# A change to a kernel

A Trainium2 kernel in raw Bass. Each change is traced through the code before it is run; then its result is given, and at the end why.

## The inputs

The reference program's inputs, by name, type and shape:

~~~text
L0_attn_x: float32 [16, 256, 128]
L0_attn_gamma_in: float32 [128]
L0_attn_Wq: float32 [128, 1024]
L0_attn_Wk: float32 [128, 1024]
L0_attn_Wv: float32 [128, 1024]
L0_attn_gnn_w: float32 [2, 64, 64]
L0_attn_gnn_b: float32 [2, 64]
L0_attn_lin_w: float32 [64, 64]
L0_attn_lin_b: float32 [64]
L0_attn_Wo: float32 [1024, 128]
L0_attn_gamma_out: float32 [128]
L0_ffn_norm_weight: float32 [128]
L0_ffn_router_weight: float32 [8, 128]
L0_ffn_gate_up_weight: float32 [8, 704, 128]
L0_ffn_down_weight: float32 [8, 128, 352]
L0_ffn_residual_alpha: float32 []
~~~

## The kernel

This version passes the check below. Parts that the changes do not touch are left out, as marked.

~~~python
from contextlib import ExitStack
import concourse.bass as bass
from concourse import mybir
P = 128
BATCHES, TOKENS, DIM = 16, 256, 128
HEADS, DHEAD = 16, 64
PAIRS = HEADS // 2
TILES = TOKENS // P
HD = HEADS * DHEAD
ALL = BATCHES * TOKENS
EXPERTS, HID = 8, 352
SORTED = BATCHES - 2
# ... lines 13 to 16 left out
SIDE = TILES * CHOICES
ROOM = SORTED * TILES
STEPS = SORTED * SIDE + EXPERTS
# ... lines 20 to 22 left out
CLEAR = 8
CHUNKS = [(c, min(P, HID - c)) for c in range(0, HID, P)]
NC = len(CHUNKS)
# ... lines 26 to 35 left out
        self.sem, self.per = sem, per
    def wait(self, engine, turn, k):
        engine.wait_ge(self.sem, turn * self.per + k)
def build_program(nc, x, wq, wk, wv, wvT, gnn_w, gnn_b, lin_wT, lin_b, wo, gamma_in, gamma_out,
                  norm_w, routerT, guT, downT, alpha, slots, out):
    ctx = ExitStack()
    attn = ExitStack()
    def sb(name, shape, dt=f32, where=ctx):
        return where.enter_context(nc.sbuf_tensor(name, shape, dt))
    def sem(name):
        return ctx.enter_context(nc.semaphore(name))
    with ctx:
        bank = [ctx.enter_context(nc.psum_tensor(f"bank{i}", [P, 512], f32)) for i in range(8)]
        x_all = sb("x_all", [P, BATCHES * TILES, DIM])
        y_all = sb("y_all", [P, BATCHES * TILES, DIM])
        ident = sb("ident", [P, P])
        half = sb("half", [P, TILES])
# ... lines 53 to 58 stand in the diff
        gin = sb("gin", [P, 1])
        yb = sb("yb", [P, 1])
        yT = sb("yT", [P, TOKENS])
# ... lines 62 to 66 left out
        t4 = sb("t4", [P, TILES, DIM])
        z4 = sb("z4", [P, TILES, DIM])
        sq4 = sb("sq4", [P, TILES, DIM])
# ... lines 70 to 74 left out
        iot = sb("iot", [P, EXPERTS])
# ... lines 76 to 80 left out
        eq_bf = sb("eq_bf", [P, SIDE + 1, EXPERTS], bf16)
        zero = sb("zero", [P, CLEAR * DIM])
        comb = sb("comb", [P, BT, EXPERTS])
        before_bf = sb("before_bf", [P, P], bf16)
        ones_bf = sb("ones_bf", [P, P], bf16)
        first_row = sb("first_row", [P, EXPERTS])
        next_row = sb("next_row", [P, EXPERTS])
# ... lines 88 to 91 left out
        tile_from = sb("tile_from", [P, ROOM])
        step_no = sb("step_no", [P, STEPS])
        upto = sb("upto", [P, EXPERTS, EXPERTS])
# ... lines 95 to 108 left out
        def at(name, shape, dt=f32):
            return sb(name, shape, dt, attn)
        raw = at("raw", [P, 3, HD])
        wvt = at("wvt", [P, PAIRS, P])
        linT = at("linT", [P, P])
        maskf = at("maskf", [P, P])
        before_f = at("before_f", [P, P])
        w_hi = at("w_hi", [P, 2, HD], f32r)
        w_lo = at("w_lo", [P, 2, HD], f32r)
        v_hi = at("v_hi", [P, HD], f32r)
        v_lo = at("v_lo", [P, HD], f32r)
# ... lines 120 to 124 left out
        kT = at("kT", [P, 2, 2, TOKENS])
# ... lines 126 to 136 left out
        wo_sb = at("wo_sb", [P, PAIRS, P])
        gw = at("gw", [P, 2, P])
        gb = at("gb", [P, 2])
        cy_hi = at("cy_hi", [P, P], f32r)
        cy_lo = at("cy_lo", [P, P], f32r)
        lwo = at("lwo", [P, PAIRS, P])
        ident_bf = at("ident_bf", [P, P], bf16)
        mask = at("mask", [P, 2, P], bf16)
        idw = at("idw", [P, 2 * P])
# ... lines 146 to 160 left out
        dn = sb("dn", [P, EXPERTS, NC, DIM])
# ... lines 162 to 164 left out
        shT = sb("shT", [P, 2, NC, P])
        zt = sb("zt", [P, 2, BLOCK], f32r)
        zout = sb("zout", [P, UNROLL, DIM])
        got = sb("got", [P, UNROLL, CHOICES, DIM])
# ... lines 169 to 178 stand in the diff
        a_xt = Signal(sem("a_xt"), 1)
        d_xt = Signal(sem("d_xt"), 1)
# ... lines 181 to 188 left out
        p_deg = Signal(sem("p_deg"), PAIRS)
# ... lines 190 to 222 left out
        d_fin, w_out = sem("d_fin"), sem("w_out")
        def xt(t):
# ... lines 225 to 231 stand in the diff
        TABLES = 11
        LOGITS, PLACES = slice(0, TILES * EXPERTS), slice(0, (SIDE + 1) * EXPERTS)
# ... lines 234 to 237 left out
        def live(g, i):
            return not isinstance(g, int) or 0 <= step(g, i) < STEPS
# ... lines 240 to 243 left out
        block = ctx.enter_context(nc.Block())
        @block.sync
# ... lines 246 to 273 stand in the diff
                if e >= 2:
                    sp.wait_ge(k_gu, 2 * (e - 1))
                sp.dma_start(raw_gu[:, e % 2, :], guT[e]).then_inc(w_gu[e % 2], 16)
            def rows_of(regs, g):
                if isinstance(g, int) and not 0 <= g < GROUPS:
                    return None
                sp.load(regs, step_row[0:1, bass.ds(g * UNROLL, UNROLL)])
                return [sp.snap(r, min_val=0, max_val=SLOT_ROWS - P) for r in regs]
            def load(g, i, row):
                if live(g, i - UNROLL):
                    s_tz.wait(sp, step(g, i - UNROLL), 1)
                sp.dma_start(zin[:, i, :], slots[bass.ds(row, P), :]).then_inc(w_zin[i].sem, 16)
            def store(g, i, row):
                d_zout.wait(sp, step(g, i), 1)
                sp.dma_start(slots[bass.ds(row, P), :], zout[:, i, :]).then_inc(w_zout[i].sem, 16)
# ... lines 289 to 296 left out
            store_reg = [sp.alloc_register(f"store_row{i}") for i in range(UNROLL)]
            sp.wait_ge(d_tab, TABLES)
            for g in range(2):
                sorted_group(g)
            with sp.Fori(2, GROUPS) as g:
# ... lines 302 to 305 left out
            for t in range(0, ROOM, BT):
                sp.wait_ge(d_fin, 2 * (t + BT))
                sp.dma_start(ov[:, t:t + BT, :], x_all[:, t:t + BT, :]).then_inc(w_out, 16)
            sp.wait_ge(d_acc, EXPERTS)
            sp.dma_start(ov[:, ROOM:, :], acc[:, :, :]).then_inc(w_out, 16)
# ... lines 311 to 342 stand in the diff
            def graph(b, n):
                s = n % 3
                d_w.wait(pool, b, n + 1)
                nc.gpsimd.tensor_tensor(ea[:, s], ea[:, s],
                                        wgt[:, s, 0:2].unsqueeze(2).to_broadcast([P, 2, P]), ALU.mult)
                nc.gpsimd.tensor_tensor(eb[:, s], eb[:, s],
                                        wgt[:, s, 2:4].unsqueeze(2).to_broadcast([P, 2, 2 * P]),
                                        ALU.mult).then_inc(p_g.sem, 1)
                nc.gpsimd.tensor_tensor(deg[:, s], den[:, s, :].unsqueeze(2).to_broadcast([P, 4, DHEAD]),
                                        rs[:, s, :].unsqueeze(2).to_broadcast([P, 4, DHEAD]),
                                        ALU.mult).then_inc(p_deg.sem, 1)
            def token_power(p, i):
                d_st.wait(pool, p, POWERS[i])
                nc.gpsimd.tensor_tensor(rs4[:, :], ve4[:, :], half[:, :], ALU.pow).then_inc(p_st.sem, 1)
# ... lines 357 to 359 left out
            def phase2(b, before, after):
# ... lines 361 to 364 left out
                if before is not None:
                    token_power(before, 1)
                if after is not None:
                    deviation(after, 1, 7)
                if before is not None:
                    token_power(before, 2)
            def phase1(b, before):
                for n in range(PAIRS):
                    if before is not None and n == PAIRS - 3:
                        d_pl.wait(pool, before, 6)
                    graph(b, n)
                    if before is not None and n == PAIRS - 3:
                        scatter(before, 0)
                    if before is not None and n >= PAIRS - 3:
# ... lines 379 to 390 stand in the diff
            with pool.Fori(1, BATCHES - 1) as b:
                phase2(b, b - 1, b + 1)
# ... lines 393 to 398 left out
            for q in range(ROOM):
# ... lines 400 to 407 left out
        def _(pe):
            def product(o, st, mo, first, last, **more):
                nc_mm = nc.tensor.matmul
                return nc_mm(o, st, mo, start=first, stop=last, **more)
            def product3(o, st_hi, st_lo, mo_hi, mo_lo, first=True, last=True, **more):
# ... lines 413 to 430 stand in the diff
                    mm = nc.tensor.transpose(bank[6][:, xt(t)], xn[:, t, :], ident[:, :])
# ... lines 432 to 437 stand in the diff
                product3(bank[1 + c][:, :], xt_hi[:, xt(t)], xt_lo[:, xt(t)],
                         v_hi[:, cols], v_lo[:, cols]).then_inc(s_v.sem, 1)
            def queries_keys(b, n):
# ... lines 441 to 445 left out
                cols = slice(n * P, (n + 1) * P)
                product3(bank[0][:, 0:TOKENS], w_hi[:, 0, cols], w_lo[:, 0, cols], xt_hi[:, :], xt_lo[:, :])
                product3(bank[0][:, TOKENS:], w_hi[:, 1, cols], w_lo[:, 1, cols],
                         xt_hi[:, :], xt_lo[:, :]).then_inc(s_qk.sem, 1)
            def scores(b, n):
# ... lines 451 to 457 left out
                product(bank[1][:, 0:2 * P], q[:, xt(0)], k[:, :, xt(0)], False, True).then_inc(s_s.sem, 1)
# ... lines 459 to 464 left out
            def transposes(b, n):
# ... lines 466 to 474 left out
                for a in range(2):
                    mm = nc.tensor.transpose(bank[4][:, a * P:(a + 1) * P], eb[:, s, a, P:], ident[:, :])
                mm.then_inc(s_t.sem, 1)
            def mixed(o, left, n):
                for tile, moving, cols in ((0, gt0, slice(0, TOKENS)), (1, gt1, slice(P, TOKENS))):
                    for a in range(2):
                        rows = slice(a * DHEAD, (a + 1) * DHEAD)
                        mm = product(o[rows, cols], left(tile, a), moving[:, n, a, :], tile == 0,
                                     tile == 1, skip_group_check=True)
                return mm
            def differences(b, n):
# ... lines 486 to 491 left out
                for t in range(TILES):
                    mm = nc.tensor.transpose(bank[5][:, TOKENS + t * P:TOKENS + (t + 1) * P],
                                             vnat[:, t, n * P:(n + 1) * P], ident[:, :])
                mm.then_inc(s_d.sem, 1)
            def degrees(b, n):
                p_deg.wait(pe, b, n + 1)
                if n >= 1:
                    d_a.wait(pe, b, n)
                for t in range(TILES):
                    mm = nc.tensor.transpose(
                        bank[6][:, xt(t)],
                        deg[:, n % 3, 2 * t:2 * t + 2, :].rearrange("p a c -> p (a c)"), ident[:, :])
                mm.then_inc(s_deg.sem, 1)
            def output_natural(b):
                d_yT.wait(pe, b, 1)
                for t in range(TILES):
# ... lines 508 to 513 stand in the diff
                product(bank[n % 2][:, 0:TOKENS], gw[:, 0, :], gvT[:, n, :], True, True).then_inc(s_f1.sem, 1)
            def layer2_in(b, n):
                a_f1.wait(pe, b, n + 1)
                if n >= 2:
                    a_g1.wait(pe, b, n - 1)
                for t in range(TILES):
                    mm = product(bank[2 + n % 2][:, xt(t)], f1T[:, n % 4, xt(t)], gw[:, 1, :], True, True)
                mm.then_inc(s_g1.sem, 1)
            def layer2(b, n):
                a_g1.wait(pe, b, n + 1)
                if n >= 2:
                    d_z2.wait(pe, b, n - 1)
                mixed(bank[4 + n % 2][:, 0:TOKENS],
                      lambda t, a: g1[:, n % 2, t, a * DHEAD:(a + 1) * DHEAD], n).then_inc(s_h2.sem, 1)
# ... lines 528 to 533 stand in the diff
                product(bank[7][:, 0:TOKENS], lwo[:, n, :], f2T[:, n % 2, :], False, False)
            def output_attended(b, pairs):
                if pairs[0] == 0:
                    d_a.wait(pe, b, PAIRS)
                for n in pairs:
                    mm = product(bank[7][:, 0:TOKENS], wo_sb[:, n, :], aT[:, n, :], False, n == PAIRS - 1)
                if n == PAIRS - 1:
                    mm.then_inc(s_y.sem, 1)
            HALVES = (range(0, PAIRS // 2), range(PAIRS // 2, PAIRS))
            def phase1(b, before, tokens_of=None):
                for n in range(PAIRS + 2):
                    if n == PAIRS + 1:
                        layer1(b, 1)
                        if tokens_of is not None:
                            d_pl.wait(pe, tokens_of, 3)
                        output_start(b, before)
                    if n >= 2:
                        transposes(b, n - 2)
                    if n + 1 < PAIRS:
# ... lines 553 to 558 stand in the diff
                        if n == 2:
                            d_ch.wait(pe, tokens_of, 1)
                        if n == 4:
                            d_y.wait(pe, before, 1)
                            places(tokens_of)
                    if n == 0 and before is not None:
                        output_graph(before, PAIRS - 1)
                    if n <= 1 and before is not None:
# ... lines 567 to 601 left out
            def tokens_transposed(p, o):
                d_st.wait(pe, p, NORMED)
                for t in range(TILES):
                    mm = nc.tensor.transpose(o[:, xt(t)], z4[:, t, :], ident[:, :])
                mm.then_inc(s_zt.sem, 1)
            def logits(p, o):
                a_zt.wait(pe, p, 1)
                for t in range(TILES):
                    mm = product(o[:, t * EXPERTS:(t + 1) * EXPERTS], zT[:, xt(t)], rtT[:, :], True, True)
                mm.then_inc(s_lg.sem, 1)
            def places(p):
# ... lines 613 to 615 left out
                for c in range(SIDE):
                    mm = product(o[:, c + 1:, :], ones_bf[:, :],
                                 eq_bf[:, c:c + 1, :].to_broadcast([P, SIDE - c, EXPERTS]), False, c == SIDE - 1,
                                 skip_group_check=True)
                mm.then_inc(s_pre.sem, 1)
# ... lines 621 to 627 left out
            def slots_transposed(g, i):
# ... lines 629 to 632 left out
                nc.tensor.transpose(bank[4][:, 0:P], zin[:, s, :], ident[:, :]).then_inc(s_tz.sem, 1)
            def sorted_gate_up(g, i, expert):
# ... lines 635 to 643 left out
                for part in range(2):
                    mm = product3(bank[2 * part + i % 2][:, 0:HID], sz_hi[:, i % 2, :], sz_lo[:, i % 2, :],
                                  half_of(gu_hi, part), half_of(gu_lo, part))
                    if part == 0:
                        mm.then_inc(s_gu.sem, 1)
                mm.then_inc(s_gu.sem, 1)
            def hidden_transposed(g, i):
# ... lines 651 to 655 left out
                for c in range(NC):
                    mm = nc.tensor.transpose(bank[5 + i % 2][:, xt(c)], shid[:, i % 2, xt(c)], ident[:, :])
                mm.then_inc(s_ht.sem, 1)
            def sorted_down(g, i, expert):
# ... lines 660 to 665 left out
                for c in range(NC):
                    mm = product(bank[7][:, 0:DIM], shT[:, i % 2, c, :],
                                 dn[:, bass.ds(e, 1), c, :].rearrange("p o d -> p (o d)"), c == 0, c == NC - 1)
                mm.then_inc(s_down.sem, 1)
# ... lines 670 to 695 left out
            def sorted_stage():
                d_z1.wait(pe, BATCHES - 1, PAIRS)
                a_g1.wait(pe, BATCHES - 1, PAIRS)
# ... lines 699 to 704 stand in the diff
                    sorted_group(g)
                expert = {i - UNROLL: e for i, e in sorted_group(GROUPS - 1).items()}
# ... lines 707 to 709 left out
            def gate_up(i):
                e, c = i // NC, i % NC
                at_, n = CHUNKS[c]
                for part, o, done in ((0, bank[i % 2], s_gt), (1, bank[2 + i % 2], s_up)):
                    cols = slice(part * HID + at_, part * HID + at_ + n)
                    if part == 0 and i >= 2:
                        pe.wait_ge(a_sg, i - 1)
                    if part == 1 and i >= 2:
# ... lines 718 to 720 left out
            def down(e):
                pe.wait_ge(d_h, (e + 1) * NC)
                if e >= 2:
                    pe.wait_ge(d_acc, e - 1)
                for t in range(BT):
                    for c, (_, n) in enumerate(CHUNKS):
                        mm = product(bank[4 + e % 2][:, xt(t)], hT[0:n, e % 2, c, xt(t)], dn[0:n, e, c, :],
                                     c == 0, c == NC - 1)
                mm.then_inc(s_dn, 1)
            def every_expert():
                pe.wait_ge(d_zt, 2 * KEPT)
                d_hid.wait(pe, STEPS, 0)
                for i in range(EXPERTS * NC):
                    gate_up(i)
                    if i == 0:
                        a_ht.wait(pe, STEPS, 0)
                        pe.wait_ge(d_comb, KEPT)
# ... lines 738 to 749 stand in the diff
            with pe.Fori(1, BATCHES - 1) as b:
                phase2(b, b - 1, b + 1)
# ... lines 752 to 760 left out
            every_expert()
        @block.scalar
# ... lines 763 to 774 stand in the diff
                    s_f1.wait(act, earlier, PAIRS)
                copy(xt_hi[:, :], bank[6][:, 0:TOKENS], scale=gin[:, :]).then_inc(a_xt.sem, 1)
            def values(b, c):
                s_v.wait(act, b, c + 1)
                t, h = c // 2, c % 2
# ... lines 780 to 785 stand in the diff
                    done = copy(kT[rows, n % 2, a, :], bank[0][rows, TOKENS:], scale=SCALE)
                done.then_inc(a_qk.sem, 1)
# ... lines 788 to 796 left out
            def graph(b, n):
                s_t.wait(act, b, n + 1)
                copy(gt0[:, n, :, :], bank[3][:, :].rearrange("p (a i) -> p a i", a=2))
                copy(gt1[:, n, :, :], bank[4][:, 0:2 * P].rearrange("p (a i) -> p a i", a=2)).then_inc(a_gt.sem, 1)
            def differences(b, n):
                s_d.wait(act, b, n + 1)
                copy(gvT[:, n, :], bank[5][:, 0:TOKENS])
                copy(vT[:, n, :], bank[5][:, TOKENS:]).then_inc(a_d.sem, 1)
# ... lines 805 to 808 left out
            def layer2_in(b, n):
                s_g1.wait(act, b, n + 1)
                copy(g1[:, n % 2, :, :],
# ... lines 812 to 816 left out
            def phase1(b, tokens_of=None):
                for n in range(PAIRS + 2):
                    if n >= 2:
                        graph(b, n - 2)
                    if n + 1 < PAIRS:
                        queries_keys(b, n + 1)
# ... lines 823 to 828 stand in the diff
                        differences(b, n - 2)
                    if tokens_of is not None and n == 2:
                        shares_ratio(tokens_of)
            def phase2(b, before, after):
                layer2_in(b, 0)
                for n in range(2, PAIRS + 2):
# ... lines 835 to 838 left out
                    if n == 8 and after is not None:
                        x_high(after, b)
                    if after is not None and n == 9:
# ... lines 842 to 848 left out
            def tokens_transposed(p, o):
                s_zt.wait(act, p, 1)
                copy(zT[:, :], o[:, 0:TOKENS], scale=normw[:, :]).then_inc(a_zt.sem, 1)
# ... lines 852 to 854 left out
            def slots_high(g, i):
# ... lines 856 to 860 left out
                copy(sz_hi[:, i % 2, :], bank[4][:, 0:P], scale=normw[:, :]).then_inc(a_zh.sem, 1)
# ... lines 862 to 868 left out
            def hidden_transposed(g, i):
# ... lines 870 to 874 left out
                copy(shT[:, i % 2, :, :],
                     bank[5 + i % 2][:, 0:NC * P].rearrange("p (c n) -> p c n", c=NC)).then_inc(a_ht.sem, 1)
# ... lines 877 to 894 left out
            def every_expert():
                for i in range(EXPERTS * NC):
                    n = CHUNKS[i % NC][1]
                    act.wait_ge(s_gt, i + 1)
# ... lines 899 to 907 stand in the diff
                values(0, c)
            phase1(0)
# ... lines 910 to 916 left out
            shares_ratio(BATCHES - 1)
            every_expert()
# ... lines 919 to 949 stand in the diff
            def stats(b, src, step):
                for t in range(TILES):
                    done = V.bn_stats(stat[:, t, :], src(t))
# ... lines 953 to 960 left out
            def normalise(b, step, power, o, src):
# ... lines 962 to 968 left out
            def norm_step(b, i):
                if i == 0:
                    stats(b, x_tile(b), 0)
                if i == 1:
                    aggregate(b, 1)
                if i == 2:
                    normalise(b, 3, 1, xh, x_tile(b))
                if i == 3:
                    wait_ahead(d_ln, b, 4)
                    stats(b, lambda t: xh[:, t, :], 4)
                if i == 4:
                    aggregate(b, 5)
                if i == 5:
                    normalise(b, 7, 2, xn, lambda t: xh[:, t, :])
            def x_low(b):
                a_xt.wait(dve, b, 1)
                V.scalar_tensor_tensor(xt_lo[:, :], bank[6][:, 0:TOKENS], gin[:, :],
                                       xt_hi[:, :].bitcast(f32), ALU.mult, ALU.subtract).then_inc(d_xt.sem, 1)
# ... lines 987 to 1006 left out
            def difference(b, n):
                a_d.wait(dve, b, n + 1)
                V.tensor_tensor(dT[:, :], gvT[:, n, :], vT[:, n, :], ALU.subtract).then_inc(d_d.sem, 1)
# ... lines 1010 to 1013 left out
            def output_bias(b):
                s_y.wait(dve, b, 1)
                V.tensor_scalar(yT[:, :], bank[7][:, 0:TOKENS], yb[:, :], None, ALU.add).then_inc(d_yT.sem, 1)
# ... lines 1017 to 1020 left out
            def phase1(b, before, tokens_of=None):
                for n in range(PAIRS + 2):
# ... lines 1023 to 1026 left out
                    if n < PAIRS:
                        maxima(b, n, 0)
                    if n >= 3:
# ... lines 1030 to 1035 stand in the diff
                        output_kept(before)
                    if tokens_of is not None:
                        routing(tokens_of, n)
                    if n >= PAIRS:
                        layer1_out(b, n - PAIRS)
                        if before is not None:
# ... lines 1042 to 1067 left out
            def split_gate_up(e):
# ... lines 1069 to 1071 left out
                V.tensor_tensor(gu_lo[:, e, :], raw_gu[:, e % 2, :], gu_hi[:, e, :].bitcast(f32),
                                ALU.subtract).then_inc(k_gu, 1)
# ... lines 1074 to 1083 left out
            def norm_tokens(p, step):
# ... lines 1085 to 1134 left out
                elif step == 9:
                    s = Steps(d_st, p, 11)
                    for t in range(TILES):
                        last = V.scalar_tensor_tensor(sq4[:, t, :], t4[:, t, :], 1.0, t4[:, t, :], ALU.mult,
# ... lines 1139 to 1151 left out
            def choose(p, part, o=None):
# ... lines 1153 to 1162 left out
                elif part == 1:
# ... lines 1164 to 1170 left out
                    for r in range(CHOICES):
                        last = V.tensor_tensor(eq[:, r, :, :], iot[:, :].unsqueeze(1).to_broadcast([P, TILES, EXPERTS]),
# ... lines 1173 to 1213 left out
            def step_table(i):
# ... lines 1215 to 1246 left out
                if i == 5:
                    dve.wait_ge(d_tab, 10)
                    V.tensor_tensor(step_f[:, 1, :], step_f[:, 1, :], step_no[:, :], ALU.add).then_inc(k_row, 1)
                    dve.wait_ge(k_row, 1)
                    then(V.tensor_scalar(step_row[:, :], step_f[:, 1, :], float(P), None, ALU.mult))
            def slots_low(g, i):
# ... lines 1253 to 1255 left out
                V.scalar_tensor_tensor(sz_lo[:, i % 2, :], bank[4][:, 0:P], normw[:, :],
                                       sz_hi[:, i % 2, :].bitcast(f32), ALU.mult, ALU.subtract).then_inc(d_zlo.sem, 1)
# ... lines 1258 to 1266 left out
            def slots_out(g, i):
# ... lines 1268 to 1273 left out
                V.tensor_copy(zout[:, s, :], bank[7][:, 0:DIM]).then_inc(d_zout.sem, 1)
            def kept_split(p):
                m = p - SORTED
                cols = slice(m * TOKENS, (m + 1) * TOKENS)
                a_zt.wait(dve, p, 1)
                V.tensor_copy(zt[:, 0, cols], zT[:, :]).then_inc(d_zt, 1)
                dve.wait_ge(d_zt, 2 * m + 1)
                V.tensor_tensor(zt[:, 1, cols], zT[:, :], zt[:, 0, cols].bitcast(f32), ALU.subtract).then_inc(d_zt, 1)
            def kept_weights(p):
                m = p - SORTED
                d_ch.wait(dve, p, d_ch.per)
                for r in range(CHOICES):
                    last = V.tensor_tensor(eq[:, r, :, :], eq[:, r, :, :],
# ... lines 1287 to 1343 left out
            def add_expert(e):
# ... lines 1345 to 1347 left out
                for t in range(BT):
                    src = x_all[:, ROOM + t, :] if e == 0 else acc[:, t, :]
                    last = V.scalar_tensor_tensor(acc[:, t, :], bank[4 + e % 2][:, xt(t)], comb[:, t, e:e + 1], src,
# ... lines 1351 to 1360 left out
            def every_expert():
                q = 0
                for i in range(EXPERTS * NC):
                    hidden(i)
                    if i % NC == 1 and i > NC:
                        add_expert(i // NC - 1)
                    if i >= 3:
                        finish(q)
                        q += 1
                add_expert(EXPERTS - 1)
# ... lines 1371 to 1381 stand in the diff
            with dve.Fori(1, BATCHES - 2) as b:
                phase2(b, b - 1, b + 1)
# ... lines 1384 to 1389 left out
def kernel(**inputs):
# ... lines 1391 to 1394 left out
    given = dict(
        x=a["attn_x"].reshape(ALL, DIM), wq=a["attn_Wq"], wk=a["attn_Wk"], wv=a["attn_Wv"],
        wvT=a["attn_Wv"].T, gnn_w=a["attn_gnn_w"], gnn_b=a["attn_gnn_b"], lin_wT=a["attn_lin_w"].T,
        lin_b=a["attn_lin_b"].reshape(DHEAD, 1), wo=a["attn_Wo"], gamma_in=a["attn_gamma_in"].reshape(DIM, 1),
        gamma_out=a["attn_gamma_out"].reshape(1, DIM), norm_w=a["ffn_norm_weight"].reshape(DIM, 1),
        routerT=a["ffn_router_weight"].T, guT=a["ffn_gate_up_weight"].transpose(0, 2, 1),
# ... lines 1401 to 1409 left out
~~~

## The check

Each version is built for the chip and then run in the instruction-level simulator with its race detector on. The run must end, and the outputs must be finite and agree with the reference within bounds. A version can fail by a data race, a semaphore race, a deadlock, NaN or inf, wrong values, a read of memory that it has not written, or a refusal by the build. The simulator fills memory that was never written with NaN and refuses most reads of bytes that still belong to an earlier tile.

## Change 1, to the kernel above

~~~diff
--- before.py
+++ after.py
@@ -53,6 +53,7 @@
         gout = sb("gout", [P, DIM])
         normw = sb("normw", [P, 1])
         hold = sb("hold", [P, 1])
+        warm = sb("warm", [P, 1])
         rtT = sb("rtT", [P, EXPERTS])
         alph = sb("alph", [P, 1])
         lb = sb("lb", [P, 1])
@@ -169,10 +170,14 @@
         hT = sb("hT", [P, 2, NC, BLOCK])
         sg = sb("sg", [P, 2, BLOCK])
         acc = sb("acc", [P, BT, DIM])
-        w_x0, w_x, w_w, w_small = sem("w_x0"), sem("w_x"), sem("w_w"), sem("w_small")
+        w_x0, w_x, w_small, w_fold = sem("w_x0"), sem("w_x"), sem("w_small"), sem("w_fold")
+        w_gin, w_raw = sem("w_gin"), [sem(f"w_raw{i}") for i in range(3)]
         w_gu = [sem(f"w_gu{i}") for i in range(2)]
         w_dn = sem("w_dn")
-        k_pool, k_dve, k_pe, k_act = sem("k_pool"), sem("k_dve"), sem("k_pe"), sem("k_act")
+        k_pads, k_half, k_ident, k_kt, k_idw = sem("k_pads"), sem("k_half"), sem("k_ident"), sem("k_kt"), sem("k_idw")
+        k_consts, k_shape, k_dn0 = sem("k_consts"), sem("k_shape"), sem("k_dn0")
+        k_high, k_low, k_vlow, k_casts = sem("k_high"), sem("k_low"), sem("k_vlow"), sem("k_casts")
+        k_fold, k_kept, k_cy, k_alph = sem("k_fold"), sem("k_kept"), sem("k_cy"), sem("k_alph")
         d_ln = Signal(sem("d_ln"), 8)
         p_ln = Signal(sem("p_ln"), 2)
         s_xt = Signal(sem("s_xt"), 1)
@@ -225,7 +230,8 @@
             return slice(t * P, (t + 1) * P)
         def tokens(b):
             return bass.ds(b * TILES, TILES)
-        SMALL_ALL = 17 * 16
+        SMALL_ALL = 12 * 16
+        FOLD_ALL = 6 * 16
         POWERS = (3, 9, 13)
         NORMED = 14
         GAP, ONE_HOT = 3, 7
@@ -246,28 +252,35 @@
         def _(sp):
             xv = x.rearrange("(t p) d -> p t d", p=P)
             sp.dma_start(x_all[:, 0:TILES, :], xv[:, 0:TILES, :]).then_inc(w_x0, 16)
-            for dst, src in ((gin[:, :], gamma_in), (normw[:, :], norm_w), (rtT[:, :], routerT),
-                             (gout[:, :], gamma_out.to_broadcast([P, DIM])),
-                             (alph[:, :], alpha.to_broadcast([P, 1]))):
-                sp.dma_start(dst, src).then_inc(w_small, 16)
-            for n, w in enumerate((wq, wk, wv)):
-                sp.dma_start(raw[:, n, :], w).then_inc(w_w, 16)
-            sp.dma_start(wvt[:, :, :], wvT.rearrange("(g p) d -> p g d", p=P)).then_inc(w_w, 16)
-            sp.dma_start(wo_sb[:, :, :], wo.rearrange("(g p) d -> p g d", p=P)).then_inc(w_w, 16)
-            sp.wait_ge(k_pool, 1)
+            sp.dma_start(raw[:, 0, :], wq).then_inc(w_raw[0], 16)
+            sp.dma_start(raw[:, 1, :], wk).then_inc(w_raw[1], 16)
+            sp.dma_start(gin[:, :], gamma_in).then_inc(w_gin, 16)
+            sp.dma_start(raw[:, 2, :], wv).then_inc(w_raw[2], 16)
+            sp.dma_start(wo_sb[:, :, :], wo.rearrange("(g p) d -> p g d", p=P)).then_inc(w_fold, 16)
+            sp.dma_start(wvt[:, :, :], wvT.rearrange("(g p) d -> p g d", p=P)).then_inc(w_fold, 16)
+            sp.wait_ge(k_pads, 1)
+            for h in range(2):
+                at_ = slice(h * DHEAD, (h + 1) * DHEAD)
+                sp.dma_start(linT[at_, at_], lin_wT).then_inc(w_fold, 16)
+                sp.dma_start(lb[at_, :], lin_b).then_inc(w_fold, 16)
             for h in range(2):
                 at_ = slice(h * DHEAD, (h + 1) * DHEAD)
                 for l in range(2):
                     sp.dma_start(gw[at_, l, at_], gnn_w[l]).then_inc(w_small, 16)
                     sp.dma_start(gb[at_, l:l + 1], gnn_b[l:l + 1, :].rearrange("o d -> d o")).then_inc(w_small, 16)
-                sp.dma_start(linT[at_, at_], lin_wT).then_inc(w_small, 16)
-                sp.dma_start(lb[at_, :], lin_b).then_inc(w_small, 16)
+            for dst, src in ((normw[:, :], norm_w), (rtT[:, :], routerT),
+                             (gout[:, :], gamma_out.to_broadcast([P, DIM])),
+                             (alph[:, :], alpha.to_broadcast([P, 1]))):
+                sp.dma_start(dst, src).then_inc(w_small, 16)
             sp.dma_start(x_all[:, TILES:, :], xv[:, TILES:, :]).then_inc(w_x, 16)
-            sp.wait_ge(k_pool, 3)
+            sp.wait_ge(k_consts, 1)
             for r in range(0, SLOT_ROWS, CLEAR * P):
                 sp.dma_start(slots[r:r + CLEAR * P, :].rearrange("(p r) d -> p (r d)", p=P),
                              zero[:, :]).then_inc(w_clear, 16)
-            sp.wait_ge(k_dve, 5)
+            sp.wait_ge(k_low, 2)
+            sp.wait_ge(k_vlow, 2)
+            sp.wait_ge(k_casts, 2)
+            sp.wait_ge(k_fold, 3)
             for c, (at_, n) in enumerate(CHUNKS):
                 sp.dma_start(dn[0:n, :, c, :], downT[:, at_:at_ + n, :].rearrange("e p d -> p e d")).then_inc(w_dn, 16)
             for e in range(EXPERTS):
@@ -311,32 +324,42 @@
             sp.wait_ge(w_out, 16 * (ROOM // BT + 1))
         @block.gpsimd
         def _(pool):
+            nc.gpsimd.memset(half[:, :], -0.5).then_inc(k_half, 1)
             nc.gpsimd.memset(gw[:, :, :], 0.0)
-            nc.gpsimd.memset(linT[:, :], 0.0).then_inc(k_pool, 1)
-            nc.gpsimd.memset(half[:, :], -0.5)
-            nc.gpsimd.memset(zero[:, :], 0.0)
-            nc.gpsimd.memset(before_f[:, :], 1.0)
-            nc.gpsimd.memset(upto[:, :, :], 1.0)
-            nc.gpsimd.memset(ones_bf[:, :], 1.0)
-            nc.gpsimd.memset(eq_bf[:, :, :], 0.0)
+            nc.gpsimd.memset(linT[:, :], 0.0).then_inc(k_pads, 1)
             nc.gpsimd.memset(ident[:, :], 0.0)
-            nc.gpsimd.memset(idw[:, :], 0.0)
             nc.gpsimd.memset(maskf[:, :], 0.0)
-            nc.gpsimd.memset(kT[:, :, :, :], 0.0).then_inc(k_pool, 1)
-            pool.wait_ge(k_pool, 2)
-            for m in (ident[:, :], idw[:, P:2 * P]):
-                nc.gpsimd.affine_select(out=m, in_=m, compare_op=ALU.not_equal, fill=1.0,
-                                        base=0, pattern=[[-1, P]], channel_multiplier=1)
+            nc.gpsimd.memset(idw[:, :], 0.0).then_inc(k_shape, 1)
+            pool.wait_ge(k_shape, 1)
+            nc.gpsimd.affine_select(out=ident[:, :], in_=ident[:, :], compare_op=ALU.not_equal, fill=1.0,
+                                    base=0, pattern=[[-1, P]], channel_multiplier=1)
             nc.gpsimd.affine_select(out=maskf[:, :], in_=maskf[:, :], compare_op=ALU.is_ge, fill=MASKED,
-                                    base=0, pattern=[[-1, P]], channel_multiplier=1)
-            nc.gpsimd.affine_select(out=before_f[:, :], in_=before_f[:, :], compare_op=ALU.is_gt, fill=0.0,
-                                    base=0, pattern=[[1, P]], channel_multiplier=-1)
-            nc.gpsimd.affine_select(out=upto[:, :, :], in_=upto[:, :, :], compare_op=ALU.is_ge, fill=0.0,
-                                    base=0, pattern=[[1, EXPERTS], [-1, EXPERTS]], channel_multiplier=0)
-            for o, by in ((iot, 1), (first_row, ROOM * P), (next_row, ROOM * P), (tile_from, P), (step_no, 1)):
-                done = nc.gpsimd.iota(o[:, :], pattern=[[by, o.shape[1]]], base=0, channel_multiplier=0,
-                                      allow_small_or_imprecise_dtypes=True)
-            done.then_inc(k_pool, 1)
+                                    base=0, pattern=[[-1, P]], channel_multiplier=1).then_inc(k_ident, 1)
+            def more_constants():
+                nc.gpsimd.affine_select(out=idw[:, P:2 * P], in_=idw[:, P:2 * P], compare_op=ALU.not_equal, fill=1.0,
+                                        base=0, pattern=[[-1, P]], channel_multiplier=1).then_inc(k_idw, 1)
+                nc.gpsimd.memset(kT[:, :, :, :], 0.0).then_inc(k_kt, 1)
+            def low_values():
+                pool.wait_ge(k_high, 3)
+                for h in range(2):
+                    cols = slice(h * 512, (h + 1) * 512)
+                    nc.gpsimd.tensor_tensor(v_lo[:, cols], raw[:, 2, cols], v_hi[:, cols].bitcast(f32),
+                                            ALU.subtract).then_inc(k_vlow, 1)
+            def late_constants():
+                nc.gpsimd.memset(zero[:, :], 0.0)
+                nc.gpsimd.memset(before_f[:, :], 1.0)
+                nc.gpsimd.memset(upto[:, :, :], 1.0)
+                nc.gpsimd.memset(ones_bf[:, :], 1.0)
+                nc.gpsimd.memset(eq_bf[:, :, :], 0.0).then_inc(k_shape, 1)
+                pool.wait_ge(k_shape, 2)
+                nc.gpsimd.affine_select(out=before_f[:, :], in_=before_f[:, :], compare_op=ALU.is_gt, fill=0.0,
+                                        base=0, pattern=[[1, P]], channel_multiplier=-1)
+                nc.gpsimd.affine_select(out=upto[:, :, :], in_=upto[:, :, :], compare_op=ALU.is_ge, fill=0.0,
+                                        base=0, pattern=[[1, EXPERTS], [-1, EXPERTS]], channel_multiplier=0)
+                for o, by in ((iot, 1), (first_row, ROOM * P), (next_row, ROOM * P), (tile_from, P), (step_no, 1)):
+                    done = nc.gpsimd.iota(o[:, :], pattern=[[by, o.shape[1]]], base=0, channel_multiplier=0,
+                                          allow_small_or_imprecise_dtypes=True)
+                done.then_inc(k_consts, 1)
             def deviation(b, step, d_step):
                 d_ln.wait(pool, b, d_step)
                 nc.gpsimd.tensor_tensor(rstd[:, :], ve[:, :], half[:, 0:TILES], ALU.pow).then_inc(p_ln.sem, 1)
@@ -379,12 +402,18 @@
                         scatter(before, n - (PAIRS - 4))
                 if before is not None:
                     z_free.wait(pool, before, z_free.per)
+            pool.wait_ge(k_half, 1)
             deviation(0, 0, 3)
+            more_constants()
             deviation(0, 1, 7)
-            pool.wait_ge(k_dve, 5)
-            nc.gpsimd.memset(dn[CHUNKS[-1][1]:P, :, NC - 1, :], 0.0).then_inc(k_pool, 1)
-            pool.wait_ge(k_pool, 4)
+            low_values()
+            late_constants()
             phase1(0, None)
+            pool.wait_ge(k_low, 2)
+            pool.wait_ge(k_vlow, 2)
+            pool.wait_ge(k_casts, 2)
+            pool.wait_ge(k_fold, 3)
+            nc.gpsimd.memset(dn[CHUNKS[-1][1]:P, :, NC - 1, :], 0.0).then_inc(k_dn0, 1)
             phase2(0, None, 1)
             phase1(1, None)
             pool.wait_ge(w_clear, 16 * (SLOT_ROWS // (CLEAR * P)))
@@ -413,18 +442,21 @@
                 product(o, st_hi, mo_lo, first, False, **more)
                 product(o, st_lo, mo_hi, False, False, **more)
                 return product(o, st_hi, mo_hi, False, last, **more)
-            def prepare_weights():
-                pe.wait_ge(k_pool, 3)
-                pe.wait_ge(w_w, 5 * 16)
-                pe.wait_ge(w_small, SMALL_ALL)
+            def folded_lin(part):
+                if part == 0:
+                    pe.wait_ge(w_fold, FOLD_ALL)
+                else:
+                    pe.wait_ge(k_kept, 1)
+                for g in range(4 * part, 4 * part + 4):
+                    mm = product(bank[7][:, (g % 4) * P:(g % 4 + 1) * P], linT[:, :], wo_sb[:, g, :], True, True)
+                mm.then_inc(k_fold, 1)
+            def folded_rest():
+                pe.wait_ge(k_kept, 2)
                 for g in range(PAIRS):
-                    mm = product(bank[2 + g // 4][:, (g % 4) * P:(g % 4 + 1) * P], linT[:, :], wo_sb[:, g, :], True, True)
-                mm.then_inc(k_pe, 1)
+                    product(bank[7][:, 0:P], wvt[:, g, :], wo_sb[:, g, :], g == 0, g == PAIRS - 1)
                 for g in range(PAIRS):
-                    mm = product(bank[4][:, 0:P], wvt[:, g, :], wo_sb[:, g, :], g == 0, g == PAIRS - 1)
-                for g in range(PAIRS):
-                    mm = product(bank[5][:, 0:1], wo_sb[:, g, :], lb[:, :], g == 0, g == PAIRS - 1)
-                mm.then_inc(k_pe, 1)
+                    mm = product(bank[7][:, P:P + 1], wo_sb[:, g, :], lb[:, :], g == 0, g == PAIRS - 1)
+                mm.then_inc(k_fold, 1)
             def x_transposed(b):
                 d_ln.wait(pe, b, 8)
                 for t in range(TILES):
@@ -432,6 +464,8 @@
                 mm.then_inc(s_xt.sem, 1)
             def values(b, c, earlier):
                 t, h = c // 2, c % 2
+                if earlier is None and c == 0:
+                    pe.wait_ge(k_vlow, 2)
                 if earlier is not None:
                     (d_z1, a_g1, a_g1, d_z2)[c].wait(pe, earlier, (PAIRS, PAIRS - 1, PAIRS, PAIRS - 1)[c])
                 cols = slice(h * 512, (h + 1) * 512)
@@ -508,6 +542,8 @@
                     mm = nc.tensor.transpose(bank[7][:, xt(t)], yT[:, xt(t)], ident[:, :])
                 mm.then_inc(s_yn.sem, 1)
             def layer1(b, n):
+                if isinstance(b, int) and b == 0 and n == 0:
+                    pe.wait_ge(w_small, SMALL_ALL)
                 a_d.wait(pe, b, n + 1)
                 if n >= 2:
                     d_z1.wait(pe, b, n - 1)
@@ -528,6 +564,9 @@
             def output_start(b, before):
                 if before is not None:
                     d_y.wait(pe, before, 1)
+                else:
+                    pe.wait_ge(k_cy, 2)
+                    pe.wait_ge(k_kept, 3)
                 product3(bank[7][:, 0:TOKENS], cy_hi[:, :], cy_lo[:, :], xt_hi[:, :], xt_lo[:, :], last=False)
             def output_graph(b, n):
                 a_f2.wait(pe, b, n + 1)
@@ -553,6 +592,11 @@
                         queries_keys(b, n + 1)
                     if n < PAIRS:
                         scores(b, n)
+                    if before is None:
+                        if n in (2, 3):
+                            folded_lin(n - 2)
+                        if n == 4:
+                            folded_rest()
                     if tokens_of is not None:
                         if n == 1:
                             logits(tokens_of, bank[6])
@@ -699,6 +743,7 @@
                 d_z2.wait(pe, BATCHES - 1, PAIRS)
                 pe.wait_ge(k_gu, 2 * EXPERTS)
                 pe.wait_ge(w_dn, 16 * NC)
+                pe.wait_ge(k_dn0, 1)
                 for g in range(2):
                     sorted_group(g)
                 with pe.Fori(2, GROUPS - 1) as g:
@@ -738,12 +783,13 @@
                     if i % NC == 0 and i > 0:
                         down(i // NC - 1)
                 down(EXPERTS - 1)
-            prepare_weights()
+            pe.wait_ge(k_ident, 1)
             x_transposed(0)
-            pe.wait_ge(k_dve, 5)
+            pe.wait_ge(k_low, 2)
             queries_keys(0, 0)
             for c in range(4):
                 values(0, c, None)
+            pe.wait_ge(k_casts, 1)
             phase1(0, None)
             phase2(0, None, 1)
             phase1(1, 0)
@@ -763,12 +809,17 @@
         def _(act):
             def copy(o, i, **more):
                 return nc.scalar.activation(o, i, ACT.Copy, **more)
-            def prepare_weights():
-                act.wait_ge(k_pe, 1)
-                copy(lwo[:, 0:4, :], bank[2][:, :].rearrange("p (g n) -> p g n", g=4))
-                copy(lwo[:, 4:8, :], bank[3][:, :].rearrange("p (g n) -> p g n", g=4))
-                act.wait_ge(k_pe, 2)
-                copy(yb[:, :], bank[5][:, 0:1]).then_inc(k_act, 1)
+            def high_weights():
+                for n, o in ((0, w_hi[:, 0, :]), (1, w_hi[:, 1, :]), (2, v_hi[:, :])):
+                    act.wait_ge(w_raw[n], 16)
+                    copy(o, raw[:, n, :]).then_inc(k_high, 1)
+            def folded_lin(part):
+                act.wait_ge(k_fold, part + 1)
+                copy(lwo[:, 4 * part:4 * part + 4, :],
+                     bank[7][:, :].rearrange("p (g n) -> p g n", g=4)).then_inc(k_kept, 1)
+            def folded_bias():
+                act.wait_ge(k_fold, 3)
+                copy(yb[:, :], bank[7][:, P:P + 1]).then_inc(k_kept, 1)
             def x_high(b, earlier):
                 s_xt.wait(act, b, 1)
                 if earlier is not None:
@@ -780,6 +831,8 @@
                 copy(vnat[:, t, h * 512:(h + 1) * 512], bank[1 + c][:, :]).then_inc(a_v.sem, 1)
             def queries_keys(b, n):
                 s_qk.wait(act, b, n + 1)
+                if isinstance(b, int) and b == 0 and n == 0:
+                    act.wait_ge(k_kt, 1)
                 copy(qT[:, n % 2, :], bank[0][:, 0:TOKENS])
                 for a in range(2):
                     rows = slice(a * DHEAD, (a + 1) * DHEAD)
@@ -823,6 +876,13 @@
                     if n < PAIRS:
                         exps(b, n, 0)
                         exps(b, n, 1)
+                    if isinstance(b, int) and b == 0:
+                        if n in (2, 3):
+                            folded_lin(n - 2)
+                        if n == 4:
+                            folded_bias()
+                    if isinstance(b, int) and b == 0 and n == PAIRS:
+                        act.wait_ge(w_small, SMALL_ALL)
                     if n >= PAIRS:
                         gelu1(b, n - PAIRS)
                     if n >= 2:
@@ -899,9 +959,10 @@
                     if i >= 2:
                         act.wait_ge(d_h, i - 1)
                     nc.scalar.activation(sg[0:n, i % 2, :], bank[i % 2][0:n, :], ACT.Silu).then_inc(a_sg, 1)
-            act.wait_ge(w_small, SMALL_ALL)
-            act.wait_ge(k_pool, 2)
-            prepare_weights()
+            act.wait_ge(k_half, 1)
+            copy(warm[:, :], half[:, 0:1])
+            high_weights()
+            act.wait_ge(w_gin, 16)
             x_high(0, None)
             queries_keys(0, 0)
             for c in range(4):
@@ -919,31 +980,30 @@
         @block.vector
         def _(dve):
             V = nc.vector
-            def prepare_weights():
-                dve.wait_ge(k_pool, 3)
+            def low_weights(n):
+                dve.wait_ge(k_high, n + 1)
+                V.tensor_tensor(w_lo[:, n, :], raw[:, n, :], w_hi[:, n, :].bitcast(f32),
+                                ALU.subtract).then_inc(k_low, 1)
+            def mask_casts():
+                dve.wait_ge(k_ident, 1)
                 V.tensor_copy(ident_bf[:, :], ident[:, :])
-                V.tensor_copy(before_bf[:, :], before_f[:, :])
                 for a in range(2):
-                    V.tensor_copy(mask[:, a, :], maskf[:, :])
-                dve.wait_ge(w_w, 5 * 16)
-                V.tensor_copy(v_hi[:, :], raw[:, 2, :])
-                for n in range(2):
-                    done = V.tensor_copy(w_hi[:, n, :], raw[:, n, :])
-                done.then_inc(k_dve, 1)
-                dve.wait_ge(k_dve, 1)
-                V.tensor_tensor(v_lo[:, :], raw[:, 2, :], v_hi[:, :].bitcast(f32), ALU.subtract)
-                for n in range(2):
-                    done = V.tensor_tensor(w_lo[:, n, :], raw[:, n, :], w_hi[:, n, :].bitcast(f32), ALU.subtract)
-                done.then_inc(k_dve, 1)
-                dve.wait_ge(k_pe, 2)
-                V.tensor_copy(cy_hi[:, :], bank[4][:, 0:P]).then_inc(k_dve, 1)
-                dve.wait_ge(k_dve, 3)
-                V.tensor_tensor(cy_lo[:, :], bank[4][:, 0:P], cy_hi[:, :].bitcast(f32),
-                                ALU.subtract).then_inc(k_dve, 1)
-                dve.wait_ge(k_act, 1)
+                    done = V.tensor_copy(mask[:, a, :], maskf[:, :])
+                done.then_inc(k_casts, 1)
+            def before_cast():
+                dve.wait_ge(k_consts, 1)
+                V.tensor_copy(before_bf[:, :], before_f[:, :]).then_inc(k_casts, 1)
+            def folded_values():
+                dve.wait_ge(k_fold, 3)
+                V.tensor_copy(cy_hi[:, :], bank[7][:, 0:P]).then_inc(k_cy, 1)
+                dve.wait_ge(k_cy, 1)
+                V.tensor_tensor(cy_lo[:, :], bank[7][:, 0:P], cy_hi[:, :].bitcast(f32),
+                                ALU.subtract).then_inc(k_cy, 1)
+            def small_weights():
                 dve.wait_ge(w_small, SMALL_ALL)
-                dve.wait_ge(k_dve, 4)
-                V.tensor_scalar(alph[:, :], alph[:, :], -0.5, 2.0, ALU.max, ALU.min).then_inc(k_dve, 1)
+                V.tensor_scalar(alph[:, :], alph[:, :], -0.5, 2.0, ALU.max, ALU.min).then_inc(k_alph, 1)
+                dve.wait_ge(k_kept, 3)
+                dve.wait_ge(k_alph, 1)
             def wait_ahead(signal, turn, k):
                 signal.wait(dve, turn, k)
                 V.memset(hold[:, :], 0.0)
@@ -1030,6 +1090,8 @@
                         attended(b, n - 3)
                     if n < PAIRS:
                         maxima(b, n, 1)
+                    if before is None and n == 4:
+                        folded_values()
                     if n == 2 and before is not None:
                         output_bias(before)
                     if n == 3 and before is not None:
@@ -1371,11 +1433,18 @@
                 for q in range(q, ROOM):
                     finish(q)
             dve.wait_ge(w_x0, 16)
-            for i in range(6):
+            for i in range(5):
                 norm_step(0, i)
-            prepare_weights()
+            low_weights(0)
+            norm_step(0, 5)
+            low_weights(1)
+            dve.wait_ge(w_gin, 16)
             x_low(0)
+            mask_casts()
+            before_cast()
+            dve.wait_ge(k_idw, 1)
             phase1(0, None)
+            small_weights()
             dve.wait_ge(w_x, 16)
             phase2(0, None, 1)
             phase1(1, 0)
~~~

### Trace

1. Hunks in order.
- `warm` [P,1] is added.
- The setup semaphores `w_w`, `k_pool`, `k_dve`, `k_pe` and `k_act` give way to `w_fold`, `w_gin`, `w_raw[3]` and sixteen `k_*`.
- `SMALL_ALL` goes from 17 to 12 DMAs; `FOLD_ALL` is 6 DMAs.
- SP: loads are reordered, and the waits before `dn` are new.
- Pool: constants are split up, `v_lo` moves here, and the `dn` memset moves behind `phase1(0)`.
- PE: weight folding moves from banks 2 to 5 into bank 7, inside `phase1(0)` at n = 2, 3, 4. New waits stand in `values`, `layer1`, `output_start` and `sorted_stage`.
- ACT: `w_hi`/`v_hi` copies, `lwo` and `yb` from bank 7, and waits on `k_kt` and `w_small`.
- DVE: `w_lo`, casts, `cy_hi`/`cy_lo` from bank 7, and `small_weights` after `phase1(0)`.

2. DMA counts. `w_small` gets 2 × (2 `gw` + 2 `gb`) = 8 plus `normw`, `rtT`, `gout`, `alph` = 12, so 192 matches. `w_fold` gets `wo_sb`, `wvt`, 2 `linT`, 2 `lb` = 6, so 96 matches. Both are awaited only at the full total. Each `w_raw[n]` and `w_gin` carries one DMA and is awaited at 16.

3. Pads. `gw` and `linT` are zeroed on Pool, the second with `.then_inc(k_pads, 1)`, and SP waits for it before writing the blocks. Each Q7 core takes its share of Pool instructions in order, so the completion of the second covers the first. `gb` and `lb` are filled whole by DMA.

4. Are Pool's in-place selects ordered? `ident`, `maskf` and `idw` memsets precede `k_shape` = 1, awaited before the selects. `before_f` and `upto` precede `k_shape` = 2, awaited too. `half` precedes `k_half`, awaited by Pool before `deviation` and by ACT before `warm`. All are closed by waits.

5. Split weights. ACT waits `w_raw[n]`, writes the high part and raises `k_high`. DVE waits `k_high` n+1 and writes `w_lo`; Pool waits 3 and writes two halves of `v_lo`, giving `k_vlow` = 2. PE waits `k_low` 2 before `queries_keys(0, 0)` and `k_vlow` 2 in the first `values`. The Pool operands are all SBUF, so PSUM access is no issue; the Trainium skill does not say whether f32r output on Pool is restricted.

6. `kT`: ACT's first write waits `k_kt` 1, and the memset covers both slots. `gin` is awaited by ACT and DVE. `ident_bf` and `mask` reach PE through `k_casts` 1. `idw` is awaited by DVE before `phase1(0, None)`; its reader is in left-out lines. `gw` is awaited at PE's `layer1(0, 0)`, and `gb` by ACT at n = 8, before `gelu1`.

7. Are old bytes released before `dn` and `raw_gu` reuse attention memory? `dn` takes 8·3·128·4 = 12288 bytes, the size of `raw`. Readers of `raw` are ACT (behind `k_high`), DVE (`k_low` 2) and Pool (`k_vlow` 2). `wvt` and `linT` are read by PE (`k_fold` 3), `maskf` and `before_f` by DVE (`k_casts` 2). SP waits for all of these, and so does Pool ahead of its memset. The memset covers partitions 96 to 127 of chunk 2, the DMA 0 to 95, so they are disjoint. PE waits `k_dn0` before the sorted stage.

8. Can the new waits form a cycle? At n=2 PE issues `folded_lin(0)` after `scores(2)`; ACT takes it after `exps(2)` and gives `k_kept` 1. At n=3 PE needs that 1, and ACT gives 2 after `exps(3)`. At n=4 PE needs 2, then raises `k_fold` 3; DVE waits for it after `maxima(4, 1)`. ACT's n=3 work needs only the DVE's n=3 maxima, which are earlier. DVE's setup needs `k_high`, `k_ident`, `k_consts` and `k_idw`; Pool gives those after `deviation(0, 1, 7)`, whose steps DVE issues before the waits. `norm_step(0, 5)` needs that deviation, which precedes `low_values`. The printed waits show no cycle.

9. Bank 7 against PE. `folded_lin(1)` overwrites after `k_kept` 1, and `folded_rest` after `k_kept` 2. In `folded_rest`, columns 0:128 accumulate over 8 products and finish before the second group's start clears the bank's bits; data stay. `output_start` waits `k_cy` 2 and `k_kept` 3. Other printed users of bank 7 in batch 0 come after that. The writes are ordered.

10. Bank 7 between its two readers. ACT: `act.wait_ge(k_fold, 3)`, then `copy(yb[:, :], bank[7][:, P:P + 1])`. DVE: `dve.wait_ge(k_fold, 3)`, then `V.tensor_copy(cy_hi[:, :], bank[7][:, 0:P])`, and after `k_cy` 1 a second read for `cy_lo`. Do these meet in one bank? Columns 0:128 and 128:129 are bytes 0 to 515 of the same 2 KiB bank, over all four quadrants. In the removed code they were `bank[4]` and `bank[5]`.

11. Is there an order between them? ACT raises `k_kept` 3 afterwards, but DVE waits for that only in `small_weights`, after `phase1`. DVE raises `k_cy`, awaited by DVE itself and PE, not by ACT. ACT reaches its read after `exps(0, 4, 1)`, DVE after `maxima(0, 4, 1)`; both may be parked on the same value 3, since PE has sixteen products to finish first. Nothing in the printed lines orders them. The Trainium skill's PSUM page counts a ScalarE read with a VectorE read on one bank and quadrant as a collision, disjoint columns included, with wrong data returned.

12. Could a different ordered pattern excuse it? `x_low` reads `bank[6]` only after `a_xt`, and `slots_low` reads `bank[4]` after consuming `sz_hi`; neither shows two unordered readers of one bank.

13. Remaining: `alph` is clamped behind `w_small`, then `k_alph`; `yb` reaches `output_bias` behind `k_kept` 3; `lwo` reaches PE behind `k_kept` 3. `zero` waits `k_consts`. `warm` holds 4 bytes a partition.

14. Weighing. Memory bytes, counts and progress hold on the printed lines. One fault stands: the unordered ACT and DVE reads of bank 7 after `k_fold` 3, a PSUM bank conflict. Its reporting depends on the check treating read against read as a conflict and perhaps on overlap in time, which leaves a real chance of a pass. The forecast is a bank conflict in batch 0 at n = 4.

Verdict before the run: it fails with a data race (chance of passing: 47 in 100).

### Result

The version failed with a data race.

~~~text
PsumBankConflict: PSUM bank conflict (core 0): Activation READ(bank7) and the earlier DVE READ(bank7) both use PSUM bank 7, partitions 0-31, and nothing orders them: the earlier instruction is DVE instruction #63 and engine Activation is only synchronized with DVE instructions through #62.
Prior Instruction I-4558 : DVE TensorCopy wait:S[k_fold]>=3 out=[dt.float32r@cy_hi_set:[[128, 128], [1, 128]]] in=[dt.float32@bank7_set:[[512, 128], [1, 128]]]  update:S[k_cy]++1
Current Instruction I-3605 : ACT Activation wait:S[k_fold]>=3 out=[dt.float32@yb_set:[[1, 128], [1, 1]]] in=[dt.float32@bank7_set+128:[[512, 128], [1, 1]], 0, 1, 0] func=ActivationFunctionType.Copy  update:S[k_kept]++1
~~~

## Trying a fix

Steps 10 and 11 found it: ACT I-3605 (`yb`) and DVE I-4558 (`cy_hi`) wait only for `k_fold` 3. A repair can order the readers; making DVE wait for `k_kept` 3 also covers the `cy_lo` read and keeps the fold in bank 7.

~~~diff
--- before.py
+++ after.py
@@ -996,4 +996,5 @@
             def folded_values():
                 dve.wait_ge(k_fold, 3)
+                dve.wait_ge(k_kept, 3)
                 V.tensor_copy(cy_hi[:, :], bank[7][:, 0:P]).then_inc(k_cy, 1)
                 dve.wait_ge(k_cy, 1)
~~~

`k_kept` reaches 3 only when ACT's `yb` copy has completed, so both DVE reads of bank 7 follow it. Only three increments exist, all by ACT. ACT reaches that copy after `exps(0, 4, 1)`, which needs DVE's `maxima(0, 4, 1)`, issued before `folded_values`, so no printed cycle arises. PE still waits for both readers. The remaining risk is a second fault in left-out lines, hidden by the first; a pass is likely. Chance of passing: 84 in 100.

The patched version failed with a data race.

~~~text
RaceCondition: Serialization hazard (Pool instruction with Q7 core 6 writing SBUF partitions 96-111 then Pool instruction with Q7 core 0 writing SBUF partitions 96-111): the earlier instruction is Pool instruction #55 and engine Pool is only synchronized with Pool instructions through #48 when the current instruction issues; two Q7 cores both reading, or both writing, the same 16 SBUF partitions at the same time can corrupt data and hang the Pool engine (seen on trn2 hardware). Make the Pool engine wait for the earlier instruction's completion before it issues the current one.
Earlier instruction:
I-446 :  PL TensorTensor out=[dt.float32@deg_set+256:[[768, 128], [1, 256]]] in=[dt.float32@den_set+4:[[12, 128], [1, 4], [0, 64]], dt.float32@rs_set+4:[[12, 128], [1, 4], [0, 64]]] op=AluOpType.mult  update:S[p_deg]++1
Current instruction:
[cut]
~~~

### A second try, on top of the first

The bank 7 conflict is gone, and a fault that it hid shows. The message, cut before the current instruction, sets Q7 core 6 writing partitions 96-111 in Pool #55 (I-446, `deg`, slot 1) against core 0 writing the same ones, with Pool synchronized only through #48. Slot 1 fits the last `graph`, since 7 % 3 is 1. The current instruction is likely the `dn` memset: `CHUNKS[-1][1]` is 352 - 256 = 96, and cores count from the start partition. The change moved it behind `phase1(0, None)`, whose `deg` writes it does not await, and dropped the old `pool.wait_ge(k_pool, 4)` after it. Step 7 checked only bytes. A repair can wait for `p_deg` at 8 before the memset and `k_dn0` after it; moving it before the phase would deadlock on `k_fold` 3.

~~~diff
--- before.py
+++ after.py
@@ -414,5 +414,7 @@
             pool.wait_ge(k_casts, 2)
             pool.wait_ge(k_fold, 3)
+            p_deg.wait(pool, 0, PAIRS)
             nc.gpsimd.memset(dn[CHUNKS[-1][1]:P, :, NC - 1, :], 0.0).then_inc(k_dn0, 1)
+            pool.wait_ge(k_dn0, 1)
             phase2(0, None, 1)
             phase1(1, None)
~~~

`p_deg` has per `PAIRS`, so turn 0 with `PAIRS` waits for 8, the count after the last `deg` of batch 0. The earlier Pool instructions are covered by it. The wait on `k_dn0` holds `phase2(0, None, 1)` until the memset is complete. Pool itself raises both counts earlier in its order, so neither wait can deadlock, and batch 1's `p_deg` increments follow the wait. A third, still hidden fault is the remaining risk. Chance of passing: 86 in 100.

The patched version passed the check.

The pass confirms that no other fault remains that the check reports; the patched version was not run on a chip. The patch cures both faults and keeps the fold in bank 7, giving up the overlap of the `yb` and `cy_hi` reads. The Pool waits were tested only together. That the current instruction was the `dn` memset is inferred, since the message is cut before it; the start at partition 96 and the pass with waits around that memset fit it. That placing the memset before the phase, behind the same waits, would deadlock leans on left-out lines, `transposes`' waits among them.

## Why change 1 failed

The first fault rests on the rule of the Trainium skill's PSUM page: two engines on one bank and quadrant need an order between them, reads included. Separate banks gave these reads that protection before the change.

The second rule comes from the message: two Q7 cores must not both read, or both write, the same 16 partitions at once. The GPSIMD page adds that consecutive Pool instructions are no barrier between the cores. Before the change the memset stood ahead of `phase1(0, None)`, where no `deg` product was pending, and a wait for its own completion kept the later Pool work behind it.

A chip could be harmed: the PSUM page measured overlapping ScalarE and VectorE reads raising `PSUM_COLLISION`, mostly with wrong data. The message reports that the core hazard was seen on trn2 hardware, where it can corrupt data and hang the Pool engine. Neither overlap of this kernel was run on a chip.

The trace in hindsight. The forecast was right about the first fault. Steps 10 and 11 decided it, and the result settles step 14's doubt whether read against read is reported.

Step 14's "One fault stands" is false: the second run showed a hazard between Q7 cores. Step 7 asked whether the bytes around the `dn` memset were free and disjoint, but not which core serves partition 96 when an operand starts there, nor which Pool instructions were still running.

Step 8 is false in "Pool gives those after `deviation(0, 1, 7)`": `k_high` comes from ACT, `k_ident` precedes both deviations, and `k_idw` is raised between them; only `k_consts` comes after. Its "needs only the DVE's n=3 maxima" is also false: ACT's `folded_lin(1)` waits for PE's `k_fold` 2, and `graph(0, 1)` for `s_t`. The absence of a cycle survives both.

Step 12's "after consuming `sz_hi`", step 6 on `idw` and step 7 on which attention tensors `dn` overlays lean on left-out lines.

To carry over. When setup results are packed into one PSUM bank, list every engine that reads them and look for a semaphore between the readers; a shared wait on the producer, or disjoint columns, does not order two reads of one bank and quadrant. When a Pool instruction whose operand starts at another partition moves, find the Pool instructions around it that put a different Q7 core on the same 16 partitions, both reading or both writing them. Check that each such earlier one is complete before it is issued, and that it is complete before each such later one is issued.
